# Subject-conditioned routed mixture of experts, then a ternary-weight squared-ReLU layer

A Trainium2 kernel in raw Bass, and a series of changes to it. Each change is traced through the code, then its result is given.

The kernel mixes 1024 token rows by subject, routes each row to 6 of 32 experts, adds two shared experts, and then runs a quantized ternary layer with Hadamard transforms. Each engine has its own queue in one block, and every cross-engine order is a counting semaphore; most vector instructions that feed each other are chained through `dve_chain`. Routing sorts token slots into 80 tiles of 128 rows, and the expert phase walks them two per step in 10 rounds of 4 steps. In each step the pool queue gathers rows from `xf_dram`, the tensor engine transposes and multiplies, the scalar and vector engines empty PSUM, and the sync queue stores `yv` to `y_dram`. The eight PSUM banks and several SBUF areas, such as `y_area`, `rows_area` and `xT_area`, are used again by later phases under different views.

## The inputs

The reference program's inputs, by name, type and shape:

~~~text
x: float32 [32, 32, 256]
itok_B_0_7: int32 [32]
fside_8xS_0: float32 [8, 32]
L0_cond_weights: float32 [8, 32, 32]
L0_ffn_gate_w: float32 [32, 256]
L0_ffn_w11: float32 [32, 128, 256]
L0_ffn_w33: float32 [32, 128, 256]
L0_ffn_w22: float32 [32, 256, 128]
L0_ffn_sw1: float32 [256, 256]
L0_ffn_sw2: float32 [256, 256]
L0_ffn_sw3: float32 [256, 256]
L1_cond_weights: float32 [8, 32, 32]
L1_ffn_w_up: float32 [512, 256]
L1_ffn_w_down: float32 [256, 512]
~~~

## The kernel

This version passes the check below.

~~~python
from contextlib import ExitStack
import numpy as np
import concourse.bass as bass
from concourse import mybir
P = 128
B, S, D = 32, 32, 256
N = B * S
NT = N // P
NPAIR = NT // 2
BPT = P // S
KD = D // P
SUBJ = 8
E, INTER = 32, 128
GROUPS, TOPK_G, TOPK = 8, 4, 6
ROUTE_SCALE = 2.5
SHARED = 2
EA = E + SHARED
WCOLS = KD * 2 * INTER + D
TILES = -(-(N * TOPK // P + E - 1) // 8) * 8
UNROLL = 4
STEPS = TILES // 2
ROUNDS = STEPS // UNROLL
UP = 512
KU = UP // P
QMAX = 127.0
EPS = 1e-5
MAGIC = 12582912.0
F32 = mybir.dt.float32
F16 = mybir.dt.float16
BF16 = mybir.dt.bfloat16
I32 = mybir.dt.int32
ALU = mybir.AluOpType
ACT = mybir.ActivationFunctionType
AX = mybir.AxisListType
C_ID = 0
C_HAD = C_ID + P
C_LOWER = C_HAD + P
C_IOTA = C_LOWER + P
C_DIAG = C_IOTA + P
C_TOKEN = C_DIAG + BPT
C_END = C_TOKEN + NT
def build(nc, x, subj_rows, bias, gate, experts, cond, w_up, w_down, consts, out, xf_dram, y_dram):
    ctx = ExitStack()
    with ctx:
        def sb(name, shape, dt=F32):
            return ctx.enter_context(nc.sbuf_tensor(name, shape, dt))
        def sem(name):
            return ctx.enter_context(nc.semaphore(name))
        ps = ctx.enter_context(nc.psum_tensor("ps", [P, 8, 512], F32))
        X = sb("X", [P, NT, D])
        cst = sb("cst", [P, C_END])
        ident, had, lower = (cst[:, c:c + P] for c in (C_ID, C_HAD, C_LOWER))
        iota = cst[:, C_IOTA:C_IOTA + P]
        diag = cst[:, C_DIAG:C_DIAG + BPT]
        token = cst[:, C_TOKEN:C_TOKEN + NT]
        identb = sb("identb", [P, P], BF16)
        lowerb = sb("lowerb", [P, P], BF16)
        onesb = sb("onesb", [P, P], BF16)
        ones = sb("ones", [P, P])
        iota16 = sb("iota16", [P, P], F16)
        magic = sb("magic", [P, 1])
        subj = sb("subj", [P, NT], I32)
        subj_f = sb("subj_f", [P, NT])
        subj_mask = sb("subj_mask", [P, NT, SUBJ])
        bias_s = sb("bias_s", [P, SUBJ])
        bias_t = sb("bias_t", [P, NT, SUBJ])
        bias_row = sb("bias_row", [P, NT])
        cond_w = sb("cond_w", [P, 2, SUBJ, S])
        cond_sel = sb("cond_sel", [P, 2, NT, S])
        cond_bd = sb("cond_bd", [P, 2, NT, P])
        gate_s = sb("gate_s", [P, KD, E])
        rows_area = sb("rows_area", [P, NT * D])
        rows = rows_area[:, :].rearrange("p (i d) -> p i d", i=NT)
        XHT = rows_area[:, :].rearrange("p (a n) -> p a n", a=KD)
        xT_area = sb("xT_area", [P, NT * D])
        xT = xT_area[:, :].rearrange("p (k n) -> p k n", k=KD)
        XH = xT_area[:, :].rearrange("p (i a c) -> p i a c", i=NT, a=KD)
        scores = sb("scores", [P, NT, E])
        gmax = sb("gmax", [P, NT, 2 * GROUPS])
        gtop = sb("gtop", [P, NT, 8])
        grep = sb("grep", [P, NT, 2 * GROUPS])
        gmask = sb("gmask", [P, NT, GROUPS])
        smask = sb("smask", [P, NT, E])
        stop8 = sb("stop8", [P, NT, 8])
        srep = sb("srep", [P, NT, E])
        chosen = sb("chosen", [P, NT, E], BF16)
        wsum = sb("wsum", [P, NT])
        wrec = sb("wrec", [P, NT])
        tiles_of = sb("tiles_of", [P, E])
        tiles_end = sb("tiles_end", [P, E])
        tiles_from = sb("tiles_from", [P, E])
        begun = sb("begun", [P, E])
        tile_e = sb("tile_e", [P, 1])
        expert_of = sb("expert_of", [1, TILES], I32)
        turnover = sb("turnover", [P, NT, E])
        place = sb("place", [P, NT, E])
        place8 = sb("place8", [P, NT, 8])
        part8 = sb("part8", [P, NT, 8])
        tile8 = sb("tile8", [P, NT, 8])
        fetch = sb("fetch", [P, NT, 8], I32)
        weight = sb("weight", [P, NT, TOPK])
        hot_row = sb("hot_row", [P, 2, TOPK, P], F16)
        hot_tile = sb("hot_tile", [P, 2, TOPK, TILES], F16)
        slot_token = sb("slot_token", [P, TILES], I32)
        now = sb("now", [P, UNROLL, 2], I32)
        W = sb("W", [P, EA, WCOLS])
        wflat = W[:, :, :].rearrange("p e c -> p (e c)")
        YG, NR = NT * TOPK * D, KU * N
        yg = wflat[:, 0:YG].rearrange("p (i k d) -> p i k d", i=NT, k=TOPK)
        r, r2, r3 = (wflat[:, YG + n * NR:YG + (n + 1) * NR].rearrange("p (m n) -> p m n", m=KU) for n in range(3))
        sg = sb("sg", [P, 2, 2, INTER])
        h = sb("h", [P, 2, 2, INTER])
        hT = sb("hT", [P, 2, 2 * P])
        xg_area = sb("xg_area", [P, UNROLL * 2 * D])
        xg = xg_area[:, :].rearrange("p (u t d) -> p u t d", u=UNROLL, t=2)
        q1c, q1 = (xg_area[:, n * 1024:(n + 1) * 1024].bitcast(BF16).rearrange("p (i d) -> p i d", i=NT) for n in range(2))
        xgT_area = sb("xgT_area", [P, 2 * 512])
        xgT = xgT_area[:, :].rearrange("p (u t k n) -> p u t k n", u=2, t=2, k=KD)
        q1T = xgT_area[:, :].bitcast(BF16).rearrange("p (k n) -> p k n", k=KD)
        y_area = sb("y_area", [P, UNROLL * 2 * D])
        yv = y_area[:, :].rearrange("p (u c) -> p u c", u=UNROLL)
        match = y_area[:, 0:NT * TOPK * E].rearrange("p (i k e) -> p i k e", i=NT, k=TOPK)
        wq_area = sb("wq_area", [P, 2048])
        up_s, down_s = wq_area[:, 0:1024], wq_area[:, 1024:2048]
        q1t = wq_area[:, :].rearrange("p (i d) -> p i d", i=NT)
        w_abs = sb("w_abs", [P, 2])
        w_tot = sb("w_tot", [P, 2])
        w_inv = sb("w_inv", [P, 2])
        wt_area = sb("wt_area", [P, 2048])
        w_t = wt_area[:, :].rearrange("p (n c) -> p n c", n=2)
        q2c, q2, q2T = (wt_area[:, n * 512:(n + 1) * 512].bitcast(BF16).rearrange("p (u c) -> p u c", u=2) for n in range(3))
        wc_area = sb("wc_area", [P, 1024])
        w_c = wc_area[:, :].bitcast(BF16).rearrange("p (n c) -> p n c", n=2)
        q2t = wc_area[:, :].rearrange("p (u c) -> p u c", u=2)
        tern = sb("tern", [P, 2, KD * UP], BF16)
        amax1, m1, i1, qs1, f1, fsq, amax2, m2, i2, qs2, f2 = (
            sb(n, [P, NT]) for n in "amax1 m1 i1 qs1 f1 fsq amax2 m2 i2 qs2 f2".split())
        def named(names):
            return [sem(name) for name in names.split()]
        cst_in, small_in, x_in, gate_in, wq_in, sw_in, w_in, xf_out, out_done = named(
            "cst_in small_in x_in gate_in wq_in sw_in w_in xf_out out_done")
        xg_in = named(" ".join(f"xg_in{u}" for u in range(UNROLL)))
        y_out = named(" ".join(f"y_out{u}" for u in range(UNROLL)))
        yg_in = named(" ".join(f"yg_in{i}" for i in range(NT)))
        filled, cond_ready, rows_psum, rows_ready, xT_psum, xT_ready, logits_psum, scores_ready = named(
            "filled cond_ready rows_psum rows_ready xT_psum xT_ready logits_psum scores_ready")
        w_abs_ready, w_tot_psum, w_inv_ready, w_t_ready, tern_ready = named("w_abs_ready w_tot_psum w_inv_ready w_t_ready tern_ready")
        sgu, ssg, sh, sht_psum, sht, sy = named("sh_gu_ready sh_sg_ready sh_h_ready sh_ht_psum sh_ht_ready sh_y_done")
        base_ready, chosen_ready, rank_psum, place_ready, tile_e_ready, tile_e_psum, expert_ready, hot_ready, hot_used, now_ready, slots_ready = named(
            "base_ready chosen_ready rank_psum place_ready tile_e_ready tile_e_psum expert_ready hot_ready hot_used now_ready slots_ready")
        xa_psum, xgT_ready, gu_ready, sg_ready, h_ready, ht_psum, ht_ready, y_psum, y_copied = named(
            "xa_psum xgT_ready gu_ready sg_ready h_ready ht_psum ht_ready y_psum y_copied")
        fetch_ready, xh_ready, sd_psum, xht_ready, hd_psum = named("fetch_ready xh_ready sd_psum xht_ready hd_psum")
        qs1_ready, q1t_ready, q1_ready, q1T_psum, q1T_ready = named("qs1_ready q1t_ready q1_ready q1T_psum q1T_ready")
        up_psum, r_ready, r2_ready, mixed_ready, f_psum = named("up_psum r_ready r2_ready mixed_ready f_psum")
        qs2_ready, q2t_ready, q2_ready, q2T_psum, q2T_ready, d_psum, final_ready = named(
            "qs2_ready q2t_ready q2_ready q2T_psum q2T_ready d_psum final_ready")
        dve_chain = sem("dve_chain")
        block = ctx.enter_context(nc.Block())
        SH = SHARED * NPAIR
        WCHUNK = 4
        flat2 = "p t c -> p (t c)"
        @block.sync
        def _(sp):
            sp.dma_start(cst[:, :], consts).then_inc(cst_in, 16)
            sp.dma_start(subj[:, :], subj_rows).then_inc(small_in, 16)
            sp.dma_start(bias_s[:, :], bias).then_inc(small_in, 16)
            sp.dma_start(cond_w[:, :, :, :], cond).then_inc(small_in, 16)
            sp.dma_start(X[:, :, :], x).then_inc(x_in, 16)
            sp.dma_start(gate_s[:, :, :], gate).then_inc(gate_in, 16)
            sp.dma_start(W[:, E:EA, :], experts[E:EA].rearrange("e p c -> p e c")).then_inc(sw_in, 16)
            sp.dma_start(up_s, w_up).then_inc(wq_in, 16)
            sp.dma_start(down_s, w_down).then_inc(wq_in, 16)
            sp.wait_ge(rows_ready, NT)
            sp.dma_start(xf_dram.rearrange("(i p) d -> p i d", p=P), rows).then_inc(xf_out, 16)
            for e in range(0, E, WCHUNK):
                sp.dma_start(W[:, e:e + WCHUNK, :], experts[e:e + WCHUNK].rearrange("e p c -> p e c")).then_inc(w_in, 16)
            def store(s0, u, s):
                sp.wait_ge(y_copied, s0 + (u + 1))
                sp.dma_start(y_rows[:, s, :], yv[:, u, :]).then_inc(y_out[u], 16)
            y_rows = y_dram.rearrange("(p s t) d -> p s (t d)", p=P, t=2)
            for u in range(UNROLL):
                store(0, u, u)
            with sp.Fori(1, ROUNDS) as it:
                for u in range(UNROLL):
                    sp.wait_ge(y_copied, it * UNROLL + (u + 1))
                    sp.dma_start(y_rows[:, bass.ds(it * UNROLL + u, 1), :].rearrange("p a c -> p (a c)"), yv[:, u, :]
                                 ).then_inc(y_out[u], 16)
            for i in range(NT):
                sp.wait_ge(final_ready, i + 1)
                sp.dma_start(out[i], X[:, i, :]).then_inc(out_done, 16)
            sp.wait_ge(out_done, 16 * NT)
        @block.gpsimd
        def _(pool):
            nc.gpsimd.memset(ones[:, :], 1.0)
            nc.gpsimd.memset(onesb[:, :], 1.0)
            nc.gpsimd.memset(magic[:, :], MAGIC)
            nc.gpsimd.memset(gmax[:, :, GROUPS:], -1.0)
            pool.wait_ge(cst_in, 16)
            nc.gpsimd.tensor_copy(identb[:, :], ident)
            nc.gpsimd.tensor_copy(lowerb[:, :], lower)
            nc.gpsimd.tensor_copy(iota16[:, :], iota).then_inc(filled, 1)
            def gather(s0, u):
                nc.gpsimd.tensor_copy(now[:, u, :], slot_token[:, bass.ds(s0 * 2 + 2 * u, 2)]).then_inc(now_ready, 1)
                pool.wait_ge(now_ready, s0 + (u + 1))
                pool.wait_ge(xf_out, 16)
                for t in range(2):
                    nc.gpsimd.indirect_dma_start(xg[:, u, t, :], None, xf_dram,
                                                 bass.IndirectOffsetOnAxis(now[:, u, t:t + 1], 0)).then_inc(xg_in[u], 16)
            pool.wait_ge(slots_ready, 1)
            for u in range(UNROLL):
                gather(0, u)
            with pool.Fori(1, ROUNDS) as it:
                for u in range(UNROLL):
                    pool.wait_ge(xa_psum, it * UNROLL + (u + 1 - UNROLL))
                    gather(it * UNROLL, u)
            pool.wait_ge(fetch_ready, 1)
            for u in range(UNROLL):
                pool.wait_ge(y_out[u], 16 * ROUNDS)
            for i in range(NT):
                for k in range(TOPK):
                    nc.gpsimd.indirect_dma_start(yg[:, i, k, :], None, y_dram,
                                                 bass.IndirectOffsetOnAxis(fetch[:, i, k:k + 1], 0)).then_inc(yg_in[i], 16)
        def halfbank(b):
            return ps[:, b, :].rearrange("p (t c) -> p t c", t=2)
        @block.tensor
        def _(pe):
            T = nc.tensor
            pe.wait_ge(x_in, 16)
            pe.wait_ge(cond_ready, 1)
            for i in range(NT):
                T.matmul(halfbank(i // 2)[:, i % 2, :], cond_bd[:, 0, i, :], X[:, i, :], start=True, stop=True).then_inc(rows_psum, 1)
            pe.wait_ge(filled, 1)
            for q in range(NPAIR):
                pe.wait_ge(rows_ready, 2 * q + 2)
                if q >= 2:
                    pe.wait_ge(xT_ready, q - 1)
                for t in range(2):
                    for k in range(KD):
                        at = k * 256 + t * P
                        mm = T.transpose(ps[:, 4 + q % 2, at:at + P], rows[:, 2 * q + t, k * P:(k + 1) * P], ident)
                mm.then_inc(xT_psum, 1)
            pe.wait_ge(gate_in, 16)
            for i in range(NT):
                pe.wait_ge(xT_ready, i // 2 + 1)
                for k in range(KD):
                    mm = T.matmul(ps[:, 7, i * E:(i + 1) * E], xT[:, k, i * P:(i + 1) * P], gate_s[:, k, :],
                                  start=(k == 0), stop=(k == KD - 1))
            mm.then_inc(logits_psum, 1)
            for q in range(NPAIR):
                T.matmul(ps[:, q, :], ident, X[:, 2 * q:2 * q + 2, :].rearrange(flat2),
                         start=True, stop=False, skip_group_check=True)
            def sh_gate_up(s):
                e, q = E + s // NPAIR, s % NPAIR
                if s >= 2:
                    pe.wait_ge(sh, s - 1)
                for t in range(2):
                    i = 2 * q + t
                    for k in range(KD):
                        mm = T.matmul(halfbank(4 + s % 2)[:, t, :], xT[:, k, i * P:(i + 1) * P],
                                      W[:, e, k * 256:(k + 1) * 256], start=(k == 0), stop=(k == KD - 1))
                mm.then_inc(sgu, 1)
            def sh_turn(s):
                pe.wait_ge(sh, s + 1)
                for t in range(2):
                    mm = T.transpose(ps[:, 6, t * P:(t + 1) * P], h[:, s % 2, t, :], ident)
                mm.then_inc(sht_psum, 1)
            def sh_down(s):
                e, q = E + s // NPAIR, s % NPAIR
                pe.wait_ge(sht, s + 1)
                for t in range(2):
                    mm = T.matmul(halfbank(q)[:, t, :], hT[:, s % 2, t * P:(t + 1) * P], W[:, e, 512:512 + D],
                                  start=False, stop=(e == EA - 1), skip_group_check=True)
                mm.then_inc(sy, 1)
            def ranks():
                pe.wait_ge(chosen_ready, 1)
                T.matmul(ps[:, 7, 256:512], lowerb[:, :], chosen[:, :, :].rearrange("p i e -> p (i e)"), start=True, stop=False)
                for j in range(NT - 1):
                    mm = T.matmul(ps[:, 7, 256 + (j + 1) * E:512].rearrange("p (i e) -> p i e", e=E), onesb[:, :],
                                  chosen[:, j, :].unsqueeze(1).broadcast_to([P, NT - 1 - j, E]),
                                  start=False, stop=(j == NT - 2))
                for j in range(NT):
                    mm = T.matmul(ps[:, 7, 0:E], onesb[:, :], chosen[:, j, :], start=(j == 0), stop=(j == NT - 1))
                mm.then_inc(rank_psum, 1)
            def tile_experts():
                pe.wait_ge(tile_e_ready, 1)
                pe.wait_ge(place_ready, 1)
                T.matmul(ps[0:1, 7, 64:64 + TILES], tile_e[:, :], ident[:, 0:TILES], start=True, stop=True).then_inc(tile_e_psum, 1)
            def invert(i):
                pe.wait_ge(hot_ready, i + 1)
                pe.wait_ge(expert_ready, 1)
                for k in range(TOPK):
                    mm = T.matmul(ps[:, 7, 160:160 + TILES], hot_row[:, i % 2, k, :], hot_tile[:, i % 2, k, :],
                                  start=(i == 0 and k == 0), stop=(i == NT - 1 and k == TOPK - 1))
                mm.then_inc(hot_used, 1)
            pe.wait_ge(w_abs_ready, 1)
            pe.wait_ge(xT_ready, NPAIR)
            T.matmul(ps[:, 6, 0:2], ones[:, :], w_abs[:, :], start=True, stop=True).then_inc(w_tot_psum, 1)
            pe.wait_ge(sw_in, 16)
            sh_gate_up(0)
            sh_gate_up(1)
            pe.wait_ge(w_inv_ready, 1)
            for s in range(SH):
                sh_turn(s)
                if s + 2 < SH:
                    sh_gate_up(s + 2)
                if s == 3:
                    ranks()
                if s == 4:
                    tile_experts()
                sh_down(s)
                if s >= 4:
                    for i in range(2 * (s - 4), 2 * (s - 4) + 2):
                        invert(i)
            def turn_in(s0, u):
                pe.wait_ge(xg_in[u % UNROLL], s0 * (32 // UNROLL) + 32 * (u // UNROLL + 1))
                for t in range(2):
                    for k in range(KD):
                        at = (2 * t + k) * P
                        mm = T.transpose(ps[:, u % 2, at:at + P], xg[:, u % UNROLL, t, k * P:(k + 1) * P], ident)
                mm.then_inc(xa_psum, 1)
            def experts_of(s0, u):
                return [pe.value_load(expert_of[0:1, bass.ds(s0 * 2 + (2 * u + t), 1)], min_val=0, max_val=E - 1)
                        for t in range(2)]
            def gate_up(s0, u):
                es = experts_of(s0, u)
                pe.wait_ge(xgT_ready, s0 + (u + 1))
                for t, e in enumerate(es):
                    for k in range(KD):
                        mm = T.matmul(halfbank(2 + u % 2)[:, t, :], xgT[:, u % 2, t, k, :],
                                      W[:, bass.ds(e, 1), k * 256:(k + 1) * 256], start=(k == 0), stop=(k == KD - 1))
                mm.then_inc(gu_ready, 1)
            def turn(s0, u):
                pe.wait_ge(h_ready, s0 + (u + 1))
                for t in range(2):
                    mm = T.transpose(ps[:, 4 + u % 2, t * P:(t + 1) * P], h[:, u % 2, t, :], ident)
                mm.then_inc(ht_psum, 1)
            def down(s0, u, first=False):
                es = experts_of(s0, u)
                pe.wait_ge(ht_ready, s0 + (u + 1))
                if not first:
                    pe.wait_ge(y_copied, s0 + (u - 1))
                for t, e in enumerate(es):
                    mm = T.matmul(halfbank(6 + u % 2)[:, t, :], hT[:, u % 2, t * P:(t + 1) * P],
                                  W[:, bass.ds(e, 1), 512:512 + D], start=True, stop=True)
                mm.then_inc(y_psum, 1)
            def round_(s0, first=False, last=False):
                for u in range(UNROLL):
                    if not last or u + 3 < UNROLL:
                        turn_in(s0, u + 3)
                    if not last or u + 2 < UNROLL:
                        gate_up(s0, u + 2)
                    if not last or u + 1 < UNROLL:
                        turn(s0, u + 1)
                    down(s0, u, first and u < 2)
            pe.wait_ge(slots_ready, 1)
            pe.wait_ge(base_ready, NPAIR)
            pe.wait_ge(expert_ready, 1)
            turn_in(0, 0)
            turn_in(0, 1)
            pe.wait_ge(w_in, 16 * (E // WCHUNK))
            gate_up(0, 0)
            turn_in(0, 2)
            gate_up(0, 1)
            turn(0, 0)
            round_(0, first=True)
            with pe.Fori(1, ROUNDS - 1) as it:
                round_(it * UNROLL)
            round_(STEPS - UNROLL, last=True)
            def halves(q):
                pe.wait_ge(xh_ready, q + 1)
                if q >= 2:
                    pe.wait_ge(xht_ready, q - 1)
                for t in range(2):
                    for a in range(KD):
                        at = a * 256 + t * P
                        mm = nc.tensor.matmul(ps[:, 4 + q % 2, at:at + P], XH[:, 2 * q + t, a, :], cond_bd[:, 1, 2 * q + t, :],
                                              start=True, stop=True)
                mm.then_inc(sd_psum, 1)
            def hadamard1(q):
                pe.wait_ge(xht_ready, q + 1)
                if q >= 2:
                    pe.wait_ge(q1t_ready, q - 1)
                for t in range(2):
                    i = 2 * q + t
                    for a in range(KD):
                        at = t * 256 + a * P
                        mm = nc.tensor.matmul(ps[:, 6 + q % 2, at:at + P], XHT[:, a, i * P:(i + 1) * P], had,
                                              start=True, stop=True)
                mm.then_inc(hd_psum, 1)
            def turn1(q):
                pe.wait_ge(q1_ready, q + 1)
                if q >= 2:
                    pe.wait_ge(q1T_ready, q - 1)
                bank = ps[:, q % 2, :].bitcast(BF16)
                for t in range(2):
                    for k in range(KD):
                        at = k * 256 + t * P
                        mm = nc.tensor.transpose(bank[:, at:at + P], q1[:, 2 * q + t, k * P:(k + 1) * P], identb[:, :])
                mm.then_inc(q1T_psum, 1)
            def up(half):
                pe.wait_ge(q1T_ready, 2 * half + 2)
                for m in range(KU):
                    u = KU * half + m
                    if u >= 2:
                        pe.wait_ge(r2_ready, u - 1)
                    for k in range(KD):
                        mm = nc.tensor.matmul(ps[:, 2 + u % 2, :], tern[:, 0, k * UP + m * P:k * UP + (m + 1) * P],
                                              q1T[:, k, half * 512:(half + 1) * 512], start=(k == 0), stop=(k == KD - 1))
                    mm.then_inc(up_psum, 1)
            pe.wait_ge(cond_ready, 2)
            pe.wait_ge(y_copied, STEPS)
            pe.wait_ge(tern_ready, 1)
            for q in range(NPAIR):
                halves(q)
                hadamard1(q)
                turn1(q)
                if q % 2:
                    up(q // 2)
            def hadamard2(i):
                pe.wait_ge(mixed_ready, i // 4 + 1)
                if i >= 4:
                    pe.wait_ge(q2t_ready, i - 3)
                for a in range(KU):
                    mm = nc.tensor.matmul(ps[:, 4 + i % 4, a * P:(a + 1) * P], r2[:, a, i * P:(i + 1) * P], had,
                                          start=True, stop=True)
                mm.then_inc(f_psum, 1)
            def turn2(i):
                pe.wait_ge(q2_ready, i + 1)
                if i >= 2:
                    pe.wait_ge(q2T_ready, i - 1)
                bank = ps[:, i % 2, :].bitcast(BF16)
                for a in range(KU):
                    mm = nc.tensor.transpose(bank[:, a * P:(a + 1) * P], q2[:, i % 2, a * P:(a + 1) * P], identb[:, :])
                mm.then_inc(q2T_psum, 1)
            def down2(i):
                pe.wait_ge(q2T_ready, i + 1)
                if i >= 2:
                    pe.wait_ge(final_ready, i - 1)
                for a in range(KU):
                    mm = nc.tensor.matmul(ps[:, 2 + i % 2, 0:D], q2T[:, i % 2, a * P:(a + 1) * P], tern[:, 1, a * D:(a + 1) * D],
                                          start=(a == 0), stop=(a == KU - 1))
                mm.then_inc(d_psum, 1)
            for i in range(NT + 2):
                if i < NT:
                    hadamard2(i)
                if 1 <= i <= NT:
                    turn2(i - 1)
                if i >= 2:
                    down2(i - 2)
        @block.scalar
        def _(act):
            A = nc.scalar
            for i in range(NT):
                act.wait_ge(rows_psum, i // 2 * 2 + 2)
                A.activation(rows[:, i, :], halfbank(i // 2)[:, i % 2, :], ACT.Identity, bias=bias_row[:, i:i + 1]
                             ).then_inc(rows_ready, 1)
            act.wait_ge(logits_psum, 1)
            A.activation(scores[:, :, :].rearrange("p i e -> p (i e)"), ps[:, 7, 0:NT * E], ACT.Sigmoid).then_inc(scores_ready, 1)
            act.wait_ge(w_inv_ready, 1)
            for n, w in enumerate((up_s, down_s)):
                ins = A.activation(w_t[:, n, :], w, ACT.Identity, bias=magic[:, :], scale=w_inv[:, n:n + 1])
            ins.then_inc(w_t_ready, 1)
            def sh_silu(s):
                act.wait_ge(sgu, s + 1)
                A.activation(sg[:, s % 2, :, :], halfbank(4 + s % 2)[:, :, 0:INTER], ACT.Silu).then_inc(ssg, 1)
            sh_silu(0)
            for s in range(SH):
                if s + 1 < SH:
                    sh_silu(s + 1)
                act.wait_ge(sht_psum, s + 1)
                A.copy(hT[:, s % 2, :], ps[:, 6, 0:256]).then_inc(sht, 1)
            act.wait_ge(sy, SH)
            for q in range(NPAIR):
                A.copy(X[:, 2 * q:2 * q + 2, :].rearrange(flat2), ps[:, q, :]).then_inc(base_ready, 1)
            def copy_in(s0, u):
                act.wait_ge(xa_psum, s0 + (u + 1))
                A.copy(xgT_area[:, u % 2 * 512:(u % 2 + 1) * 512], ps[:, u % 2, :]).then_inc(xgT_ready, 1)
            def silu(s0, u):
                act.wait_ge(gu_ready, s0 + (u + 1))
                A.activation(sg[:, u % 2, :, :], halfbank(2 + u % 2)[:, :, 0:INTER], ACT.Silu).then_inc(sg_ready, 1)
            def copy_h(s0, u):
                act.wait_ge(ht_psum, s0 + (u + 1))
                A.copy(hT[:, u % 2, :], ps[:, 4 + u % 2, 0:256]).then_inc(ht_ready, 1)
            def round_(s0, last=False):
                for u in range(UNROLL):
                    if not last or u + 3 < UNROLL:
                        copy_in(s0, u + 3)
                    if not last or u + 2 < UNROLL:
                        silu(s0, u + 2)
                    if not last or u + 1 < UNROLL:
                        copy_h(s0, u + 1)
            copy_in(0, 0)
            copy_in(0, 1)
            silu(0, 0)
            copy_in(0, 2)
            silu(0, 1)
            copy_h(0, 0)
            with act.Fori(0, ROUNDS - 1) as it:
                round_(it * UNROLL)
            round_(STEPS - UNROLL, last=True)
            def xht(q):
                act.wait_ge(sd_psum, q + 1)
                nc.scalar.copy(XHT[:, :, q * 256:(q + 1) * 256], ps[:, 4 + q % 2, :].rearrange("p (a n) -> p a n", a=KD)
                               ).then_inc(xht_ready, 1)
            def q1t_(q):
                act.wait_ge(qs1_ready, q + 1)
                for t in range(2):
                    ins = nc.scalar.activation(q1t[:, 2 * q + t, :], ps[:, 6 + q % 2, t * 256:(t + 1) * 256], ACT.Identity,
                                               bias=magic[:, :], scale=qs1[:, 2 * q + t:2 * q + t + 1])
                ins.then_inc(q1t_ready, 1)
            def q1T_(q):
                act.wait_ge(q1T_psum, q + 1)
                nc.scalar.copy(q1T[:, :, q * 256:(q + 1) * 256],
                               ps[:, q % 2, :].bitcast(BF16)[:, 0:512].rearrange("p (k n) -> p k n", k=KD)).then_inc(q1T_ready, 1)
            def relu(u):
                act.wait_ge(up_psum, u + 1)
                half, m = divmod(u, KU)
                nc.scalar.activation(r[:, m, half * 512:(half + 1) * 512], ps[:, 2 + u % 2, :], ACT.Relu).then_inc(r_ready, 1)
            for q in range(NPAIR):
                xht(q)
                q1t_(q)
                q1T_(q)
                if q % 2:
                    for m in range(KU):
                        relu(q // 2 * KU + m)
            for i in range(NT + 1):
                if i < NT:
                    act.wait_ge(qs2_ready, i + 1)
                    if i >= 2:
                        act.wait_ge(q2_ready, i - 1)
                    nc.scalar.activation(q2t[:, i % 2, :], ps[:, 4 + i % 4, :], ACT.Identity, bias=magic[:, :],
                                         scale=qs2[:, i:i + 1]).then_inc(q2t_ready, 1)
                if i >= 1:
                    act.wait_ge(q2T_psum, i)
                    if i >= 3:
                        act.wait_ge(d_psum, i - 2)
                    nc.scalar.copy(q2T[:, (i - 1) % 2, :],
                                   ps[:, (i - 1) % 2, :].bitcast(BF16)[:, 0:512]).then_inc(q2T_ready, 1)
        @block.vector
        def _(v):
            chained = [0]
            def link(ins):
                chained[0] += 1
                ins.then_inc(dve_chain, 1)
                v.wait_ge(dve_chain, chained[0])
            V = nc.vector
            def bc(ap, dims, shape):
                for d in dims:
                    ap = ap.unsqueeze(d)
                return ap.broadcast_to(shape)
            v.wait_ge(cst_in, 16)
            v.wait_ge(small_in, 48)
            link(V.tensor_copy(subj_f[:, :], subj[:, :]))
            link(V.tensor_tensor(subj_mask[:, :, :], bc(subj_f[:, :], [2], [P, NT, SUBJ]), bc(iota[:, 0:SUBJ], [1], [P, NT, SUBJ]),
                                 ALU.is_equal))
            link(V.tensor_tensor(bias_t[:, :, :], bc(bias_s[:, :], [1], [P, NT, SUBJ]), subj_mask[:, :, :], ALU.mult))
            V.tensor_reduce(bias_row[:, :], bias_t[:, :, :], AX.X, ALU.add)
            def spread(area):
                return area[:, :].rearrange("p (i n s) -> p i n s", i=NT, n=SUBJ)
            def condition(layer, cond_t):
                link(V.tensor_tensor(cond_t, bc(cond_w[:, layer, :, :], [1], [P, NT, SUBJ, S]),
                                     bc(subj_mask[:, :, :], [3], [P, NT, SUBJ, S]), ALU.mult))
                link(V.tensor_reduce(cond_sel[:, layer, :, :], cond_t.rearrange("p i n s -> p i s n"), AX.X, ALU.add))
                V.tensor_tensor(cond_bd[:, layer, :, :].rearrange("p i (j s) -> p i j s", j=BPT),
                                bc(cond_sel[:, layer, :, :], [2], [P, NT, BPT, S]),
                                bc(bc(diag, [1], [P, NT, BPT]), [3], [P, NT, BPT, S]), ALU.mult).then_inc(cond_ready, 1)
            condition(0, spread(y_area))
            for q in range(NPAIR):
                v.wait_ge(xT_psum, q + 1)
                V.tensor_copy(xT[:, :, q * 256:(q + 1) * 256], ps[:, 4 + q % 2, :].rearrange("p (k n) -> p k n", k=KD)
                              ).then_inc(xT_ready, 1)
            v.wait_ge(wq_in, 32)
            V.tensor_reduce(w_abs[:, 0:1], up_s, AX.X, ALU.add, apply_absolute_value=True)
            V.tensor_reduce(w_abs[:, 1:2], down_s, AX.X, ALU.add, apply_absolute_value=True).then_inc(w_abs_ready, 1)
            v.wait_ge(w_tot_psum, 1)
            link(V.tensor_scalar(w_tot[:, :], ps[:, 6, 0:2], 1.0 / (UP * D), EPS, ALU.mult, ALU.max))
            V.reciprocal(w_inv[:, :], w_tot[:, :]).then_inc(w_inv_ready, 1)
            def sh_mul(s):
                v.wait_ge(ssg, s + 1)
                if s >= 2:
                    v.wait_ge(sht_psum, s - 1)
                V.tensor_tensor(h[:, s % 2, :, :], sg[:, s % 2, :, :], halfbank(4 + s % 2)[:, :, INTER:], ALU.mult).then_inc(sh, 1)
            groups = [P, NT, GROUPS, E // GROUPS]
            def grouped(t):
                return t[:, :, :].rearrange("p i (g m) -> p i g m", g=GROUPS)
            v.wait_ge(scores_ready, 1)
            link(V.tensor_reduce(gmax[:, :, 0:GROUPS], grouped(scores), AX.X, ALU.max))
            for i in range(NT):
                ins = V.max(gtop[:, i, :], gmax[:, i, 0:GROUPS])
            link(ins)
            link(V.memset(gtop[:, :, TOPK_G:], -1.0))
            for i in range(NT):
                ins = V.match_replace(grep[:, i, :], gtop[:, i, :], gmax[:, i, :], -2.0)
            link(ins)
            link(V.tensor_scalar(gmask[:, :, :], grep[:, :, 0:GROUPS], 0.0, None, ALU.is_lt))
            link(V.tensor_tensor(grouped(smask), grouped(scores), bc(gmask[:, :, :], [3], groups), ALU.mult))
            link(V.tensor_scalar(gmask[:, :, :], gmask[:, :, :], 1.0, None, ALU.subtract))
            sh_mul(0)
            link(V.tensor_tensor(grouped(smask), grouped(smask), bc(gmask[:, :, :], [3], groups), ALU.add))
            for i in range(NT):
                ins = V.max(stop8[:, i, :], smask[:, i, :])
            link(ins)
            link(V.memset(stop8[:, :, TOPK:], -1.0))
            for i in range(NT):
                ins = V.match_replace(srep[:, i, :], stop8[:, i, :], smask[:, i, :], -2.0)
            link(ins)
            sh_mul(1)
            link(V.tensor_scalar(smask[:, :, :], smask[:, :, :], 0.0, None, ALU.is_ge))
            V.scalar_tensor_tensor(chosen[:, :, :], srep[:, :, :], 0.0, smask[:, :, :], ALU.is_lt, ALU.mult).then_inc(chosen_ready, 1)
            v.wait_ge(chosen_ready, 1)
            link(V.tensor_tensor(scores[:, :, :], scores[:, :, :], chosen[:, :, :], ALU.mult))
            link(V.tensor_reduce(wsum[:, :], scores[:, :, :], AX.X, ALU.add))
            sh_mul(2)
            link(V.reciprocal(wrec[:, :], wsum[:, :]))
            link(V.scalar_tensor_tensor(scores[:, :, :], scores[:, :, :], ROUTE_SCALE, bc(wrec[:, :], [2], [P, NT, E]),
                                        ALU.mult, ALU.mult))
            sh_mul(3)
            v.wait_ge(rank_psum, 1)
            link(V.tensor_scalar(tiles_of[:, :], ps[:, 7, 0:E], 1.0 / P, 0.5 - 0.5 / P, ALU.mult, ALU.add))
            link(V.tensor_scalar(tiles_of[:, :], tiles_of[:, :], MAGIC, MAGIC, ALU.add, ALU.subtract))
            link(V.tensor_tensor_scan(tiles_end[:, :], ones[:, 0:E], tiles_of[:, :], 0.0, ALU.mult, ALU.add))
            link(V.tensor_tensor(tiles_from[:, :], tiles_end[:, :], tiles_of[:, :], ALU.subtract))
            link(V.tensor_scalar(begun[:, :], tiles_end[:, :], token[:, 0:1], None, ALU.is_le))
            V.tensor_reduce(tile_e[:, :], begun[:, :], AX.X, ALU.add).then_inc(tile_e_ready, 1)
            rank = ps[:, 7, 256:512].rearrange("p (i e) -> p i e", e=E)
            link(V.tensor_scalar(turnover[:, :, :], rank, 1.0 / P, 0.5 / P - 0.5, ALU.mult, ALU.add))
            link(V.tensor_scalar(turnover[:, :, :], turnover[:, :, :], MAGIC, MAGIC, ALU.add, ALU.subtract))
            link(V.scalar_tensor_tensor(turnover[:, :, :], turnover[:, :, :], 1.0 - P * TILES,
                                        bc(tiles_from[:, :], [1], [P, NT, E]), ALU.mult, ALU.add))
            V.scalar_tensor_tensor(place[:, :, :], rank, float(TILES), turnover[:, :, :], ALU.mult, ALU.add).then_inc(place_ready, 1)
            v.wait_ge(place_ready, 1)
            link(V.scalar_tensor_tensor(place[:, :, :], place[:, :, :], 1.0, chosen[:, :, :], ALU.add, ALU.mult))
            sh_mul(4)
            for i in range(NT):
                ins = V.max(place8[:, i, :], place[:, i, :])
            link(ins)
            link(V.tensor_scalar(part8[:, :, :], place8[:, :, :], 1.0 / TILES, -0.5 - 0.5 / TILES, ALU.mult, ALU.add))
            link(V.tensor_scalar(part8[:, :, :], part8[:, :, :], MAGIC, MAGIC, ALU.add, ALU.subtract))
            link(V.scalar_tensor_tensor(tile8[:, :, :], part8[:, :, :], -float(TILES), place8[:, :, :], ALU.mult, ALU.add))
            link(V.tensor_scalar(tile8[:, :, :], tile8[:, :, :], 1.0, None, ALU.subtract))
            v.wait_ge(tile_e_psum, 1)
            V.tensor_scalar(expert_of[:, :], ps[0:1, 7, 64:64 + TILES], float(E - 1), None, ALU.min).then_inc(expert_ready, 1)
            def one_hot(i):
                if i >= 2:
                    v.wait_ge(hot_used, i - 1)
                for k in range(TOPK):
                    V.tensor_scalar(hot_row[:, i % 2, k, :], iota16[:, :], part8[:, i, k:k + 1], None, ALU.is_equal)
                    ins = V.tensor_scalar(hot_tile[:, i % 2, k, :], iota16[:, 0:TILES], tile8[:, i, k:k + 1], token[:, i:i + 1],
                                          ALU.is_equal, ALU.mult)
                ins.then_inc(hot_ready, 1)
            one_hot(0)
            one_hot(1)
            sh_mul(5)
            one_hot(2)
            one_hot(3)
            sh_mul(6)
            one_hot(4)
            one_hot(5)
            sh_mul(7)
            one_hot(6)
            one_hot(7)
            v.wait_ge(hot_used, NT)
            V.tensor_copy(slot_token[:, :], ps[:, 7, 160:160 + TILES]).then_inc(slots_ready, 1)
            V.tensor_scalar(fetch[:, :, :], place8[:, :, :], 1.0, None, ALU.subtract).then_inc(fetch_ready, 1)
            each = [P, NT, TOPK, E]
            link(V.tensor_tensor(match, bc(place8[:, :, 0:TOPK], [3], each), bc(place[:, :, :], [2], each), ALU.is_equal))
            link(V.tensor_tensor(match, match, bc(scores[:, :, :], [2], each), ALU.mult))
            link(V.tensor_reduce(weight[:, :, :], match, AX.X, ALU.add))
            def mul(s0, u):
                v.wait_ge(sg_ready, s0 + (u + 1))
                V.tensor_tensor(h[:, u % 2, :, :], sg[:, u % 2, :, :], halfbank(2 + u % 2)[:, :, INTER:], ALU.mult).then_inc(h_ready, 1)
            def copy_y(s0, u, first=False):
                v.wait_ge(y_psum, s0 + (u + 1))
                if not first:
                    v.wait_ge(y_out[u], s0 * (16 // UNROLL))
                V.tensor_copy(yv[:, u, :], ps[:, 6 + u % 2, :]).then_inc(y_copied, 1)
            def round_(s0, first=False, last=False):
                for u in range(UNROLL):
                    if not last or u + 2 < UNROLL:
                        mul(s0, u + 2)
                    copy_y(s0, u, first)
            mul(0, 0)
            mul(0, 1)
            round_(0, first=True)
            with v.Fori(1, ROUNDS - 1) as it:
                round_(it * UNROLL)
            round_(STEPS - UNROLL, last=True)
            v.wait_ge(w_t_ready, 1)
            link(V.tensor_scalar(w_c, w_t, MAGIC, 1.0, ALU.subtract, ALU.min))
            V.tensor_scalar(tern[:, :, :], w_c, -1.0, None, ALU.max).then_inc(tern_ready, 1)
            condition(1, spread(rows_area))
            def combine(i):
                v.wait_ge(base_ready, i // 2 + 1)
                v.wait_ge(yg_in[i], 16 * TOPK)
                for k in range(TOPK):
                    link(V.scalar_tensor_tensor(X[:, i, :], yg[:, i, k, :], weight[:, i, k:k + 1], X[:, i, :], ALU.mult, ALU.add))
            def halves(q):
                two = X[:, 2 * q:2 * q + 2, :]
                V.tensor_tensor(XH[:, 2 * q:2 * q + 2, 0, :], two[:, :, 0:P], two[:, :, P:D], ALU.add)
                V.tensor_tensor(XH[:, 2 * q:2 * q + 2, 1, :], two[:, :, 0:P], two[:, :, P:D], ALU.subtract).then_inc(xh_ready, 1)
            def stats1(q):
                v.wait_ge(hd_psum, q + 1)
                at = slice(2 * q, 2 * q + 2)
                link(V.tensor_reduce(amax1[:, at], ps[:, 6 + q % 2, :].rearrange("p (t c) -> p t c", t=2), AX.X, ALU.max,
                                     apply_absolute_value=True))
                link(V.tensor_scalar(m1[:, at], amax1[:, at], float(D) ** -0.5, EPS, ALU.mult, ALU.max))
                link(V.reciprocal(i1[:, at], m1[:, at]))
                V.tensor_scalar(qs1[:, at], i1[:, at], QMAX * float(D) ** -0.5, None, ALU.mult).then_inc(qs1_ready, 1)
            def clip1(q):
                v.wait_ge(q1t_ready, q + 1)
                at = slice(2 * q, 2 * q + 2)
                link(V.tensor_scalar(q1c[:, at, :], q1t[:, at, :], MAGIC, QMAX, ALU.subtract, ALU.min))
                V.tensor_scalar(q1[:, at, :], q1c[:, at, :], -QMAX, None, ALU.max).then_inc(q1_ready, 1)
            def scale1(half):
                at = slice(4 * half, 4 * half + 4)
                link(V.tensor_scalar(f1[:, at], m1[:, at], w_tot[:, 0:1], 1.0 / QMAX, ALU.mult, ALU.mult))
                link(V.tensor_tensor(fsq[:, at], f1[:, at], f1[:, at], ALU.mult))
                link(V.tensor_scalar(fsq[:, at], fsq[:, at], float(UP) ** -0.5, None, ALU.mult))
            def square(u):
                half, m = divmod(u, KU)
                at = slice(half * 512, (half + 1) * 512)
                v.wait_ge(r_ready, u + 1)
                V.tensor_tensor(r2[:, m, at], r[:, m, at], ps[:, 2 + u % 2, :], ALU.mult).then_inc(r2_ready, 1)
            def mix(half):
                at = slice(half * 512, (half + 1) * 512)
                a = r2[:, :, at].rearrange("p (c d) n -> p c d n", c=2)
                b = r3[:, :, at].rearrange("p (c d) n -> p c d n", c=2)
                v.wait_ge(r2_ready, KU * (half + 1))
                V.tensor_tensor(b[:, :, 0, :], a[:, :, 0, :], a[:, :, 1, :], ALU.add)
                link(V.tensor_tensor(b[:, :, 1, :], a[:, :, 0, :], a[:, :, 1, :], ALU.subtract))
                V.tensor_tensor(a[:, 0, :, :], b[:, 0, :, :], b[:, 1, :, :], ALU.add)
                V.tensor_tensor(a[:, 1, :, :], b[:, 0, :, :], b[:, 1, :, :], ALU.subtract).then_inc(mixed_ready, 1)
            for q in range(NPAIR):
                combine(2 * q)
                combine(2 * q + 1)
                halves(q)
                stats1(q)
                clip1(q)
                if q % 2:
                    scale1(q // 2)
                    for u in range(KU):
                        square(q // 2 * KU + u)
                    mix(q // 2)
            def stats2(i):
                v.wait_ge(f_psum, i + 1)
                at = slice(i, i + 1)
                link(V.tensor_reduce(amax2[:, at], ps[:, 4 + i % 4, :], AX.X, ALU.max, apply_absolute_value=True))
                link(V.tensor_scalar(m2[:, at], amax2[:, at], fsq[:, at], EPS, ALU.mult, ALU.max))
                link(V.reciprocal(i2[:, at], m2[:, at]))
                V.tensor_scalar(qs2[:, at], i2[:, at], fsq[:, at], QMAX, ALU.mult, ALU.mult).then_inc(qs2_ready, 1)
                link(V.tensor_scalar(f2[:, at], m2[:, at], w_tot[:, 1:2], 1.0 / QMAX, ALU.mult, ALU.mult))
            def clip2(i):
                v.wait_ge(q2t_ready, i + 1)
                if i >= 2:
                    v.wait_ge(q2T_psum, i - 1)
                link(V.tensor_scalar(q2c[:, i % 2, :], q2t[:, i % 2, :], MAGIC, QMAX, ALU.subtract, ALU.min))
                V.tensor_scalar(q2[:, i % 2, :], q2c[:, i % 2, :], -QMAX, None, ALU.max).then_inc(q2_ready, 1)
            def final(i):
                v.wait_ge(d_psum, i + 1)
                V.scalar_tensor_tensor(X[:, i, :], ps[:, 2 + i % 2, 0:D], f2[:, i:i + 1], X[:, i, :],
                                       ALU.mult, ALU.add).then_inc(final_ready, 1)
            for i in range(NT + 2):
                if i < NT:
                    stats2(i)
                if 1 <= i <= NT:
                    clip2(i - 1)
                if i >= 2:
                    final(i - 2)
def hadamard(n):
    m = np.ones((1, 1), np.float32)
    while m.shape[0] < n:
        m = np.block([[m, m], [m, -m]])
    return m
def constants():
    c = np.zeros((P, C_END), np.float32)
    c[:, C_ID:C_ID + P] = np.eye(P)
    c[:, C_HAD:C_HAD + P] = hadamard(P)
    c[:, C_LOWER:C_LOWER + P] = np.arange(P)[:, None] < np.arange(P)
    c[:, C_IOTA:C_IOTA + P] = np.arange(P)
    c[:, C_DIAG:C_DIAG + BPT] = np.arange(P)[:, None] // S == np.arange(BPT)
    c[:, C_TOKEN:C_TOKEN + NT] = np.arange(P)[:, None] + P * np.arange(NT)
    return c
def kernel(**inputs):
    import concourse.bacc as _bacc
    from concourse.bass_utils import run_bass_kernel_spmd as _run
    a = {k: np.asarray(v) for k, v in inputs.items()}
    subj = a["itok_B_0_7"]
    x = a["x"].reshape(NT, P, D).transpose(1, 0, 2)
    def cond(w):
        return np.tile(w.transpose(1, 0, 2), (BPT, 1, 1))
    def inward(w):
        t = np.swapaxes(w, -1, -2)
        t = t.reshape(*t.shape[:-2], KD, P, t.shape[-1])
        return np.swapaxes(t, -3, -2)
    def expert(w1, w3, w2):
        gu = np.concatenate([inward(w1), inward(w3)], -1).reshape(-1, P, KD * 2 * INTER)
        return np.concatenate([gu, np.swapaxes(w2, -1, -2)], -1)
    sw = [a["L0_ffn_sw1"].reshape(SHARED, INTER, D), a["L0_ffn_sw3"].reshape(SHARED, INTER, D),
          a["L0_ffn_sw2"].reshape(D, SHARED, INTER).transpose(1, 0, 2)]
    arrays = {
        "x": x,
        "subj_rows": np.repeat(subj.reshape(NT, BPT).T, S, axis=0),
        "bias": np.tile(a["fside_8xS_0"].T, (BPT, 1)),
        "gate": inward(a["L0_ffn_gate_w"]),
        "experts": np.concatenate([expert(a["L0_ffn_w11"], a["L0_ffn_w33"], a["L0_ffn_w22"]), expert(*sw)]),
        "cond": np.stack([cond(a["L0_cond_weights"]), cond(a["L1_cond_weights"])], 1),
        "w_up": inward(a["L1_ffn_w_up"]).reshape(P, KD * UP),
        "w_down": a["L1_ffn_w_down"].T.reshape(KU, P, D).transpose(1, 0, 2).reshape(P, KU * D),
        "consts": constants(),
    }
    arrays = {k: np.ascontiguousarray(v) for k, v in arrays.items()}
    nc = _bacc.Bacc("TRN2", target_bir_lowering=False, num_devices=1)
    aps = {k: nc.dram_tensor(f"in_{k}", v.shape, mybir.dt.from_np(v.dtype), kind="ExternalInput").ap() for k, v in arrays.items()}
    out = nc.dram_tensor("out_0", (NT, P, D), F32, kind="ExternalOutput").ap()
    xf_dram = nc.dram_tensor("xf_rows", (N, D), F32).ap()
    y_dram = nc.dram_tensor("y_rows", (P * TILES, D), F32).ap()
    build(nc, out=out, xf_dram=xf_dram, y_dram=y_dram, **aps)
    res = _run(nc, [{f"in_{k}": v for k, v in arrays.items()}], core_ids=[0])
    return res.results[0]["out_0"].reshape(B, S, D)
~~~

## The check

Each version is built for the chip and then run in the instruction-level simulator with its race detector on. The run must end, and the outputs must be finite and agree with the reference within bounds. A version can fail by a data race (a PSUM bank conflict among them), a semaphore race, a deadlock, NaN or inf, wrong values, a read of memory that it has not written, or a refusal by the build. The simulator fills memory that was never written with NaN and refuses most reads of bytes that still belong to an earlier tile.

## Change 1, to the kernel above

~~~diff
--- before.py
+++ after.py
@@ -203,10 +203,10 @@
             def gather(s0, u):
                 nc.gpsimd.tensor_copy(now[:, u, :], slot_token[:, bass.ds(s0 * 2 + 2 * u, 2)]).then_inc(now_ready, 1)
                 pool.wait_ge(now_ready, s0 + (u + 1))
-                pool.wait_ge(xf_out, 16)
                 for t in range(2):
                     nc.gpsimd.indirect_dma_start(xg[:, u, t, :], None, xf_dram,
                                                  bass.IndirectOffsetOnAxis(now[:, u, t:t + 1], 0)).then_inc(xg_in[u], 16)
+            pool.wait_ge(xf_out, 16)
             pool.wait_ge(slots_ready, 1)
             for u in range(UNROLL):
                 gather(0, u)
~~~

The change takes `pool.wait_ge(xf_out, 16)` out of `gather` and places it once on the pool queue, ahead of the wait on `slots_ready`. Two things are to be checked: whether every indirect read of `xf_dram`, including those inside the `Fori` loop, is ordered after the store that raises `xf_out`, and whether nothing that `xf_out` depends on is issued by the pool queue after the new wait.

`xf_dram` has one writer, the sync queue's store of `rows`, which ends in `.then_inc(xf_out, 16)`. Its readers are the two indirect DMAs of each `gather`: 4 calls ahead of the loop and 9 trips of 4 inside it, 40 calls and 80 reads. All are issued by the pool queue after the single `pool.wait_ge(xf_out, 16)`. The Trainium skill's page "DMA: Bandwidth & Descriptors" states that a wait is made on the issuing sequencer before dispatch, and that the full 16 means all data has landed. Since the rows are stored once, one passed wait covers all 80 reads.

The store waits on `rows_ready` at 8. That count comes from scalar activations behind `rows_psum`, whose matmuls wait on `x_in` and `cond_ready`; the vector side of `cond_ready` waits on `cst_in` and `small_in`. The pool queue's memsets of `ones`, `onesb`, `magic` and `gmax`, and the copy that raises `filled`, all stand ahead of the new wait. The pool queue therefore withholds nothing that the store needs, and no circle forms.

Verdict: it passes the check.

Result: the version passed the check.

## Change 2, to the kernel above

~~~diff
--- before.py
+++ after.py
@@ -284,7 +284,6 @@
                 mm.then_inc(rank_psum, 1)
             def tile_experts():
                 pe.wait_ge(tile_e_ready, 1)
-                pe.wait_ge(place_ready, 1)
                 T.matmul(ps[0:1, 7, 64:64 + TILES], tile_e[:, :], ident[:, 0:TILES], start=True, stop=True).then_inc(tile_e_psum, 1)
             def invert(i):
                 pe.wait_ge(hot_ready, i + 1)
~~~

The change removes the wait on `place_ready` from `tile_experts`, so inside that function the matmul into bank 7 of `ps` is gated by `tile_e_ready` alone. Two things are to be checked: whether the columns and written-bits that the matmul touches are free of values still needed from `ranks`, and whether every vector read of `rank` in bank 7 is ordered against that matmul's write.

`TILES` is 80, so the matmul writes columns 64 to 143 of bank 7 on partition 0. `ranks` left its counts in columns 0 to 31 and its ranks in 256 to 511. `tile_e_ready` comes from a vector chain that begins after `v.wait_ge(rank_psum, 1)`, when both accumulation groups of `ranks` have ended. The Trainium skill's page "PSUM — Partial Sum Buffer" says that a group's first matmul clears written-bits, not data. The ranks stay readable and no open sum is lost.

Two vector instructions read `rank` after `tile_e_ready` is raised: the first `turnover` operation and the one that writes `place` and raises `place_ready`. On the tensor queue, `tile_experts()` runs at `s == 4`, after `sh_turn(4)` has executed `pe.wait_ge(sh, s + 1)`, a wait for 5. The fifth increment of `sh` belongs to `sh_mul(4)`. The vector queue reaches it only past the linked `turnover` operations and its own `v.wait_ge(place_ready, 1)`. Both reads have completed before `sh` is 5, so the matmul cannot meet them in bank 7.

Verdict: it passes the check.

Result: the version passed the check.

## Change 3, to the kernel above

~~~diff
--- before.py
+++ after.py
@@ -319,13 +319,14 @@
                         at = (2 * t + k) * P
                         mm = T.transpose(ps[:, u % 2, at:at + P], xg[:, u % UNROLL, t, k * P:(k + 1) * P], ident)
                 mm.then_inc(xa_psum, 1)
-            def experts_of(s0, u):
-                return [pe.value_load(expert_of[0:1, bass.ds(s0 * 2 + (2 * u + t), 1)], min_val=0, max_val=E - 1)
-                        for t in range(2)]
-            def gate_up(s0, u):
-                es = experts_of(s0, u)
+            def experts_of(s0, steps):
+                _, es = nc.values_load_multi_w_load_instructions(
+                    expert_of[0:1, bass.ds(s0 * 2, 2 * steps)], engines=[mybir.EngineType.PE], min_val=0, max_val=E - 1,
+                    skip_runtime_bounds_check_because="the row counts experts that end and is capped at E - 1")
+                return es
+            def gate_up(es, s0, u):
                 pe.wait_ge(xgT_ready, s0 + (u + 1))
-                for t, e in enumerate(es):
+                for t, e in enumerate(es[2 * u:2 * u + 2]):
                     for k in range(KD):
                         mm = T.matmul(halfbank(2 + u % 2)[:, t, :], xgT[:, u % 2, t, k, :],
                                       W[:, bass.ds(e, 1), k * 256:(k + 1) * 256], start=(k == 0), stop=(k == KD - 1))
@@ -335,8 +336,7 @@
                 for t in range(2):
                     mm = T.transpose(ps[:, 4 + u % 2, t * P:(t + 1) * P], h[:, u % 2, t, :], ident)
                 mm.then_inc(ht_psum, 1)
-            def down(s0, u, first=False):
-                es = experts_of(s0, u)
+            def down(es, s0, u, first=False):
                 pe.wait_ge(ht_ready, s0 + (u + 1))
                 if not first:
                     pe.wait_ge(y_copied, s0 + (u - 1))
@@ -345,23 +345,25 @@
                                   W[:, bass.ds(e, 1), 512:512 + D], start=True, stop=True)
                 mm.then_inc(y_psum, 1)
             def round_(s0, first=False, last=False):
+                es = experts_of(s0, UNROLL if last else UNROLL + 2)
                 for u in range(UNROLL):
                     if not last or u + 3 < UNROLL:
                         turn_in(s0, u + 3)
                     if not last or u + 2 < UNROLL:
-                        gate_up(s0, u + 2)
+                        gate_up(es, s0, u + 2)
                     if not last or u + 1 < UNROLL:
                         turn(s0, u + 1)
-                    down(s0, u, first and u < 2)
+                    down(es, s0, u, first and u < 2)
             pe.wait_ge(slots_ready, 1)
             pe.wait_ge(base_ready, NPAIR)
             pe.wait_ge(expert_ready, 1)
             turn_in(0, 0)
             turn_in(0, 1)
             pe.wait_ge(w_in, 16 * (E // WCHUNK))
-            gate_up(0, 0)
+            es = experts_of(0, 2)
+            gate_up(es, 0, 0)
             turn_in(0, 2)
-            gate_up(0, 1)
+            gate_up(es, 0, 1)
             turn(0, 0)
             round_(0, first=True)
             with pe.Fori(1, ROUNDS - 1) as it:
~~~

The change loads the expert numbers for a whole round in one call to `values_load_multi_w_load_instructions`, in place of two `value_load` calls per `gate_up` and `down`. Two things are to be checked: whether the tensor engine can hold all of a round's values in registers until their last use, and whether each slice of `es` names the `expert_of` entries of its own step, within `TILES`.

Each step uses two expert numbers. `experts_of(s0, UNROLL + 2)` returns 12 values for a round, the last round takes 8 and the prologue 4. The prologue's values end at `gate_up(es, 0, 1)`, before `round_` loads its own, so 12 are carried through a round, from its first line to its last `down`.

`TILES` is 80. The last loop trip has `s0 = 32` and reads entries 64 to 75; the last round has `s0 = 36` and reads 72 to 79, so the loads stay inside. `gate_up` takes `es[2 * u:2 * u + 2]`, the two entries of its step. `down` now receives the whole list, and its loop still reads `for t, e in enumerate(es):`.

In `round_(0, first=True)`, the first `down(es, s0, u, first and u < 2)` would therefore run `t` from 0 to 11. `halfbank(6 + u % 2)[:, t, :]` indexes a view split by `t=2`, whose middle dimension has indices 0 and 1. At `t = 2` the index lies outside that dimension, and the kernel cannot be built.

Verdict: the build refuses it.

Result: the version was refused by the build.

~~~text
IndexError: index 2 for dimension 1 is out of range [0, 2) for [128, 2, 256]. Note bass does not support negative indexing.
  line 226, in build: @block.tensor
  line 368, in _: round_(0, first=True)
  line 356, in round_: down(es, s0, u, first and u < 2)
  line 344, in down: mm = T.matmul(halfbank(6 + u % 2)[:, t, :], hT[:, u % 2, t * P:(t + 1) * P],
~~~

## Change 4, to the kernel above

~~~diff
--- before.py
+++ after.py
@@ -119,6 +119,7 @@
         q1T = xgT_area[:, :].bitcast(BF16).rearrange("p (k n) -> p k n", k=KD)
         y_area = sb("y_area", [P, UNROLL * 2 * D])
         yv = y_area[:, :].rearrange("p (u c) -> p u c", u=UNROLL)
+        cond_t = y_area[:, :].rearrange("p (i n s) -> p i n s", i=NT, n=SUBJ)
         match = y_area[:, 0:NT * TOPK * E].rearrange("p (i k e) -> p i k e", i=NT, k=TOPK)
         wq_area = sb("wq_area", [P, 2048])
         up_s, down_s = wq_area[:, 0:1024], wq_area[:, 1024:2048]
@@ -556,16 +557,14 @@
                                  ALU.is_equal))
             link(V.tensor_tensor(bias_t[:, :, :], bc(bias_s[:, :], [1], [P, NT, SUBJ]), subj_mask[:, :, :], ALU.mult))
             V.tensor_reduce(bias_row[:, :], bias_t[:, :, :], AX.X, ALU.add)
-            def spread(area):
-                return area[:, :].rearrange("p (i n s) -> p i n s", i=NT, n=SUBJ)
-            def condition(layer, cond_t):
+            def condition(layer):
                 link(V.tensor_tensor(cond_t, bc(cond_w[:, layer, :, :], [1], [P, NT, SUBJ, S]),
                                      bc(subj_mask[:, :, :], [3], [P, NT, SUBJ, S]), ALU.mult))
                 link(V.tensor_reduce(cond_sel[:, layer, :, :], cond_t.rearrange("p i n s -> p i s n"), AX.X, ALU.add))
                 V.tensor_tensor(cond_bd[:, layer, :, :].rearrange("p i (j s) -> p i j s", j=BPT),
                                 bc(cond_sel[:, layer, :, :], [2], [P, NT, BPT, S]),
                                 bc(bc(diag, [1], [P, NT, BPT]), [3], [P, NT, BPT, S]), ALU.mult).then_inc(cond_ready, 1)
-            condition(0, spread(y_area))
+            condition(0)
             for q in range(NPAIR):
                 v.wait_ge(xT_psum, q + 1)
                 V.tensor_copy(xT[:, :, q * 256:(q + 1) * 256], ps[:, 4 + q % 2, :].rearrange("p (k n) -> p k n", k=KD)
@@ -689,7 +688,7 @@
             v.wait_ge(w_t_ready, 1)
             link(V.tensor_scalar(w_c, w_t, MAGIC, 1.0, ALU.subtract, ALU.min))
             V.tensor_scalar(tern[:, :, :], w_c, -1.0, None, ALU.max).then_inc(tern_ready, 1)
-            condition(1, spread(rows_area))
+            condition(1)
             def combine(i):
                 v.wait_ge(base_ready, i // 2 + 1)
                 v.wait_ge(yg_in[i], 16 * TOPK)
~~~

The change gives `condition` one scratch view, `cond_t` over `y_area`, for both layers, where the second layer formerly used `rows_area`. Two things are to be checked: whether layer 0's use of `cond_t` ends before `match` and `yv` take over `y_area`, and whether every store that reads `yv` has completed before `condition(1)` writes `cond_t`.

`y_area` holds 2048 columns, and `cond_t` spans all of them (8 × 8 × 32). In layer 0, the vector queue writes `cond_t` and reduces it into `cond_sel`, both under `link`, so both are complete before later vector work. `match` and `yv` are written by the same queue afterwards, and `match` ends in a linked reduce. The first place holds.

`yv` is read by the sync queue's stores, each adding 16 to `y_out[u]`. `STEPS` is 40 and `ROUNDS` is 10, so every slot is stored 10 times and its count ends at 160. The vector queue waits on these counts only in `copy_y`, with `v.wait_ge(y_out[u], s0 * (16 // UNROLL))`. In the last round `s0 = 36`, which asks for 144, or nine stores. That `copy_y` then fills the slot for the tenth.

Next come `w_t_ready`, the two `tern` operations and `condition(1)`, with no higher wait on `y_out`. Its first instruction overwrites all four slots while the tenth store of slot 0 may still be reading. That store can carry condition products into `y_dram`.

Verdict: it fails with a data race.

Result: the version failed with a data race.

~~~text
RaceCondition: Single-core race (core 0)
WRITE(y_area) without proper synchronization with prior op READ(y_area) that updates y_out0 to 160, but this WRITE only waited on y_out0 >= 144. The prior op is SDMA packets on HWDGE queue of SP (qSPDynamicHW) engines 0,1,2,3,4,5,6,7,8,9,10,11,12,13,14,15 (#54 on engine 0).
Prior Instruction I-93 :  SP DMACopy out=[dt.float32@y_rows_set:R[SP_tmp_91][[20480, 128], [1, 512]], R64[SP_bcreg1_lo:SP_bcreg1_hi]] in=[dt.float32@y_area_set:[[2048, 128], [1, 512]], R64[SP_bcreg1_lo:SP_bcreg1_hi]] queue=qSPDynamicHW mode=Copy oob_is_err=True cce_op=AluOpType.bypass single_packet=False ant_dge_precooked=True  update:S[y_out0]+=16
[cut]
~~~
